# A change to a kernel

A Trainium2 kernel in Tile. Each change is traced through the code before it is run; then its result is given, and at the end why.

## The inputs

From the reference program:

~~~python
kernel_name = 'mk_seq_preln_d2_jaxref_r8_10c911'
~~~

The reference program's inputs, by name, type and shape:

~~~text
L0_attn_x: float32 [16, 512, 128]
L0_attn_Wq: float32 [128, 128]
L0_attn_Wk: float32 [128, 128]
L0_attn_Wv: float32 [128, 128]
L0_ffn_w_gate: int32 [384, 128]
L0_ffn_w_up: int32 [384, 128]
L0_ffn_w_down: int32 [128, 384]
L1_attn_mask: int32 [2, 256]
L1_attn_Wq: float32 [128, 128]
L1_attn_Wk: float32 [128, 128]
L1_attn_Wv: float32 [128, 128]
L1_attn_gq: float32 [8]
L1_attn_bq: float32 [8]
L1_attn_gk: float32 [8]
L1_attn_bk: float32 [8]
L1_attn_Wo: float32 [128, 128]
L1_attn_bo: float32 [128]
L1_ffn_norm_w: float32 [128]
L1_ffn_router_w: float32 [128, 8]
L1_ffn_w1: float32 [8, 128, 256]
L1_ffn_w3: float32 [8, 128, 256]
L1_ffn_w2: float32 [8, 256, 128]
~~~

## The kernel

This version passes the check below. Parts that the changes do not touch are left out, as marked.

~~~python
import math
from contextlib import ExitStack
from functools import partial
import concourse.bass as bass
import concourse.tile as tile
from concourse import mybir
from concourse.masks import make_identity
from concourse._compat import with_exitstack
F32 = mybir.dt.float32
I32 = mybir.dt.int32
BF16 = mybir.dt.bfloat16
F32R = mybir.dt.float32r
AF = mybir.ActivationFunctionType
ALU = mybir.AluOpType
AX = mybir.AxisListType
P = 128
H = 16
HD = 8
G = 4
SL = H // G
PAIRS = ((0, 1), (2, 3))
W = 32
QD = 4 * (HD - 1)
VW = 168
STEPS = 2 * 4
LAG = STEPS + 1
PERIOD = SL * STEPS
BEHIND = PERIOD + 40
PARTS = (1, 2, 4, 5)
RANKS = ("second", "first", "second_max", "second_mask", "second_end", "first_end", "times_v")
HELD = 2
NEG = -(2.0 ** 100)
LOWEST = -3.0e38
LN_EPS = 1e-5
RMS_EPS = 1e-6
TOPK_EPS = 1e-9
LOOPS = 2
TOP_K = 2
REST = 4
GROUPS = (2, 4, 4, 2, 2)
ALL = 2
class InOrder:
    def __init__(self, tc, engine):
        self.tc, self.engine, self.last = tc, engine, None
    def __getattr__(self, name):
        method = getattr(self.engine, name)
        def call(*args, **kwargs):
            ins = method(*args, **kwargs)
            if self.last is not None:
                self.tc.add_manual_dep(
                    ins.ins, self.last.ins.name,
                    mybir.DependencyInfo(mybir.DependencyClass.NoSync, mybir.DependencyReason.DATA), reason="order",
                )
            self.last = ins
            return ins
        return call
@with_exitstack
def kernel_body(
    ctx: ExitStack,
    tc: tile.TileContext,
    x: bass.AP,
    a0_wq: bass.AP,
    a0_wk: bass.AP,
    a0_wv: bass.AP,
    f0_gate: bass.AP,
    f0_up: bass.AP,
    f0_down: bass.AP,
    a1_wq: bass.AP,
    a1_wk: bass.AP,
    a1_wv: bass.AP,
    a1_gq: bass.AP,
    a1_bq: bass.AP,
    a1_gk: bass.AP,
    a1_bk: bass.AP,
    a1_wo: bass.AP,
    a1_bo: bass.AP,
    f1_norm: bass.AP,
    f1_router: bass.AP,
    f1_w1: bass.AP,
    f1_w3: bass.AP,
    f1_w2: bass.AP,
    out: bass.AP,
):
    nc = tc.nc
    B, S, D = x.shape
    NT = S // P
    HID = f0_gate.shape[0]
    NHC = HID // P
    E, _, F = f1_w1.shape
    NFC = F // P
    assert D == P and S == 512 and NT == 4 and NFC == 2
    const = ctx.enter_context(tc.tile_pool(name="const", bufs=1))
    wpool = ctx.enter_context(tc.tile_pool(name="wpool", bufs=1))
    pads = ctx.enter_context(tc.tile_pool(name="pads", bufs=1))
    xs = ctx.enter_context(tc.tile_pool(name="xs", bufs=2))
    work = ctx.enter_context(tc.tile_pool(name="work", bufs=2))
    small = ctx.enter_context(tc.tile_pool(name="small", bufs=2))
    dram = ctx.enter_context(tc.tile_pool(name="dram", bufs=1, space=bass.MemoryType.DRAM))
    ps_w = ctx.enter_context(tc.tile_pool(name="ps_w", bufs=6, space=bass.MemoryType.PSUM))
    ps_a = ctx.enter_context(tc.tile_pool(name="ps_a", bufs=2, space=bass.MemoryType.PSUM))
    def bank(name):
        return ps_w.tile([P, 512], F32, tag="bank", name=name)
    def acc_tile(name):
        return ps_a.tile([P, 512], F32, tag="acc", name=name)
    ident = const.tile([P, P], F32, name="ident")
    make_identity(nc, ident)
    mhalf = const.tile([P, NT], F32, name="mhalf")
    nc.gpsimd.memset(mhalf, -0.5)
    ones_r = const.tile([P, P], F32R, name="ones_r")
    nc.gpsimd.memset(ones_r.bitcast(F32), 1.0)
    ident_r = const.tile([P, P], F32R, name="ident_r")
    nc.vector.tensor_copy(ident_r, ident)
    ident_b = const.tile([P, P], BF16, name="ident_b")
    nc.vector.tensor_copy(ident_b, ident)
    later_f = work.tile([P, P], F32, tag="xn", name="later_f")
    nc.gpsimd.memset(later_f, 0.0)
    nc.gpsimd.affine_select(
        out=later_f, in_=later_f, pattern=[[-1, P]],
        compare_op=ALU.is_ge, fill=NEG, base=0, channel_multiplier=1,
    )
    mask = const.tile([P, S], BF16, name="mask")
# ... lines 122 to 124 left out
    tri = const.tile([P, P], F32, name="tri")
    nc.gpsimd.memset(tri, 1.0)
    nc.gpsimd.affine_select(
        out=tri, in_=tri, pattern=[[1, P]], compare_op=ALU.is_gt, fill=0.0, base=0, channel_multiplier=-1,
    )
    MAXB = max(GROUPS) * NT
    MAXT = TOP_K * MAXB + E - 1
    goes_on = const.tile([P, E, MAXB], F32, name="goes_on")
    nc.gpsimd.memset(goes_on, 1.0)
    nc.gpsimd.memset(goes_on[:, :, 0:1], 0.0)
    count_i = const.tile([1, MAXT], I32, name="count_i")
    nc.gpsimd.iota(count_i, pattern=[[1, MAXT]], base=0, channel_multiplier=0)
    count = const.tile([1, MAXT], F32, name="count")
    nc.vector.tensor_copy(count, count_i)
    halves_f = work.tile([P, P], F32, tag="xn", name="halves_f")
# ... lines 140 to 142 left out
    halves = const.tile([P, P], F32R, name="halves")
    nc.vector.tensor_copy(halves, halves_f)
    order = const.tile([P, E], F32, name="order")
# ... lines 146 to 148 left out
    x_first = xs.tile([P, NT, D], F32, tag="x0", name="x0_0")
    nc.sync.dma_start(x_first, x[0].rearrange("(t p) d -> p t d", p=P))
    def row(src, n, name):
        t = const.tile([P, n], F32, name=name)
        nc.scalar.dma_start(t, src.unsqueeze(0).to_broadcast([P, n]))
        return t
    def transposed(dst, blocks):
        for i in range(0, len(blocks), 4):
            part = blocks[i : i + 4]
            pt = bank("pt_w")
            for j, blk in enumerate(part):
                pe.transpose(pt[:, j * P : (j + 1) * P], blk, ident)
            dve.tensor_copy(dst[:, i * P : (i + len(part)) * P], pt[:, : len(part) * P])
            yield 0
    def attn_weights(t, ws, name):
        raw = work.tile([P, 4, D], F32, tag="e_c", name=f"raw_{name}", bufs=3)
        for i, w in enumerate(ws):
            nc.sync.dma_start(raw[:, i, :], w)
        yield from transposed(t, [raw[:, i, :] for i in range(len(ws))])
    def int_weights(t, w, nblk, name):
        raw = work.tile([P, nblk, P], I32, tag="e_c", name=f"rawi_{name}", bufs=3)
        nc.sync.dma_start(raw, w)
        yield 0
        fl = work.tile([P, nblk, P], F32, tag="e_c", name=f"rawf_{name}", bufs=3)
        dve.tensor_copy(fl, raw)
        dve.tensor_scalar(fl, fl, 1.0 / 127.0, None, ALU.mult)
        yield 0
        yield from transposed(t, [fl[:, i, :] for i in range(nblk)])
    w0T = wpool.tile([P, 3 * D], F32, name="wT_a0")
    for _ in attn_weights(w0T, [a0_wq, a0_wk, a0_wv], "a0"):
        pass
    wgT = wpool.tile([P, NHC * P], F32, name="wT_gate")
    wuT = wpool.tile([P, NHC * P], F32, name="wT_up")
    wdT = wpool.tile([P, NHC * P], F32, name="wT_down")
    w1T = wpool.tile([P, 4 * D], F32, name="wT_a1")
    def later_weights():
        yield from int_weights(wgT, f0_gate.rearrange("(c p) d -> p c d", p=P), NHC, "gate")
        yield from int_weights(wuT, f0_up.rearrange("(c p) d -> p c d", p=P), NHC, "up")
        yield from int_weights(wdT, f0_down.rearrange("d (c h) -> d c h", h=P), NHC, "down")
        yield from attn_weights(w1T, [a1_wq, a1_wk, a1_wv, a1_wo], "a1")
        w1_heads = w1T[:, : 2 * D].rearrange("p (h d) -> p h d", d=HD)
        w1_mean = small.tile([P, 2 * H], F32, tag="wmean", name="w1_mean", bufs=1)
        dve.tensor_reduce(w1_mean, w1_heads, AX.X, ALU.add)
        dve.scalar_tensor_tensor(
            w1_heads, w1_mean.unsqueeze(2).to_broadcast([P, 2 * H, HD]), -1.0 / HD, w1_heads, ALU.mult, ALU.add
        )
        yield 0
        for i, (g, b) in enumerate(((a1_gq, a1_bq), (a1_gk, a1_bk))):
            for dst, src in ((gains, g), (shifts, b)):
                r = row(src, HD, f"row_{i}_{dst is gains}")
                yield 0
                dve.tensor_copy(dst[:, i], r.unsqueeze(1).to_broadcast([P, H, HD]))
    bo_r = row(a1_bo, D, "bo_r")
    norm_r = row(f1_norm, D, "norm_r")
    gains = const.tile([P, 2, H, HD], F32, name="gains")
    shifts = const.tile([P, 2, H, HD], F32, name="shifts")
    router_sb = wpool.tile([P, E], F32, name="router_sb")
    nc.scalar.dma_start(router_sb, f1_router)
    WC = 2 * F + NFC * D
    wcat = dram.tile([E, P, WC], F32, name="wcat")
    sent = [dram.tile([MAXT * P, D], F32, name=f"sent{i}") for i in range(2)]
    back = [dram.tile([MAXT * P, D], F32, name=f"back{i}") for i in range(2)]
    def prepare_experts():
        nc.sync.dma_start(wcat[:, :, 0:F], f1_w1)
        nc.sync.dma_start(wcat[:, :, F : 2 * F], f1_w3)
        for c in range(NFC):
            nc.sync.dma_start(
                wcat[:, :, 2 * F + c * D : 2 * F + (c + 1) * D], f1_w2[:, c * P : (c + 1) * P, :]
            )
        zero = work.tile([P, 4, D], F32, tag="gath", name="zero", bufs=1)
        nc.vector.memset(zero, 0.0)
        for t in sent:
            for i in range(0, MAXT, 4):
                n = min(4, MAXT - i)
                nc.sync.dma_start(t[i * P : (i + n) * P, :].rearrange("(i p) d -> p i d", p=P), zero[:, :n, :])
    nkeep = [dram.tile([P, NT, D], F32, name=f"nkeep{b}") for b in range(B)]
    zkeep = [dram.tile([P, NT, D], F32, name=f"zkeep{b}") for b in range(B)]
    xkeep = [dram.tile([P, NT, D], F32, name=f"xkeep{b}") for b in range(B)]
    mps = [pads.tile([P, NT * G, W], F32, name=f"mpad{k}") for k in range(2)]
    for t in mps:
        nc.gpsimd.memset(t, 0.0)
    qk_pads = [pads.tile([P, 2, NT, H, W], F32, name=f"qk{i}") for i in range(2)]
    nc.gpsimd.memset(qk_pads[1][:, 0, :, :, QD:], 0.0)
    nc.gpsimd.memset(qk_pads[1][:, 1, :, :, QD:], 1.0)
    v_pads = [[pads.tile([P, NT, VW], F32, name=f"vpad{i}_{j}") for j in range(2)] for i in range(2)]
# ... lines 234 to 238 left out
    def rest(n=REST):
        for _ in range(n):
            yield 0
    def rsqrt(dst, src, eps):
        pool.tensor_scalar(dst, src, eps, None, ALU.add)
        pool.tensor_tensor(dst, dst, mhalf, ALU.pow)
    def layernorm(src, name, xn=None, tag="xn", bufs=2):
        st = small.tile([P, NT, 6], F32, tag="st", name=f"st_{name}")
        mv = small.tile([P, NT, 2], F32, tag="mv", name=f"mv_{name}")
# ... lines 248 to 254 left out
        rs = small.tile([P, NT], F32, tag="rs", name=f"rs_{name}")
        rsqrt(rs, mv[:, :, 1], LN_EPS)
        yield from rest(2)
        off = small.tile([P, NT], F32, tag="off", name=f"off_{name}")
        dve.scalar_tensor_tensor(off, mv[:, :, 0], -1.0, rs, ALU.mult, ALU.mult)
        yield 0
        if xn is None:
            xn = work.tile([P, NT, D], F32, tag=tag, name=f"{tag}_{name}", bufs=bufs)
# ... lines 263 to 269 left out
    def feature_major(src, name, tag, then=0, bufs=1):
        pt = bank(f"pt_{name}")
        for t in range(NT):
            pe.transpose(pt[:, t * P : (t + 1) * P], src[:, t, :], ident)
        xT = work.tile([P, S], F32, tag=tag, name=f"{tag}_{name}", bufs=bufs)
        act.copy(xT, pt)
        yield then
        return xT
    def project(xT, wT, i, name):
        out = bank(f"p{'qkv'[i]}_{name}")
        for t in range(NT):
            pe.matmul(
                out[:, t * P : (t + 1) * P], xT[:, t * P : (t + 1) * P], wT[:, i * D : (i + 1) * D],
                start=True, stop=True,
            )
        return out
    def put_v(v, vp):
        act.copy(
            vp[:, :, : H * (HD + 1)].rearrange("p t (h w) -> p t h w", w=HD + 1)[:, :, :, :HD],
            v.rearrange("p (t h d) -> p t h d", t=NT, d=HD),
        )
    def put_half(src, qk, i, low):
        n = src.shape[-1]
        cols = qk[:, i, :, :, : 4 * n].rearrange("p t h (a d c) -> p (t h) a d c", a=2, c=2)
        if i == 0:
            v = src.unsqueeze(3).to_broadcast([P, NT * H, n, 2])
            hi, lo = cols[:, :, 0], cols[:, :, 1]
        else:
            v = src.unsqueeze(2).to_broadcast([P, NT * H, 2, n])
            hi, lo = cols[:, :, :, :, 0], cols[:, :, :, :, 1]
        if low:
            dve.tensor_tensor(lo.bitcast(F32R), v, hi, ALU.subtract)
        else:
            act.copy(hi.bitcast(F32R), v)
    def flip(dst, src, stop=True):
        pe.matmul(dst, src.rearrange("p g w -> p (g w)").bitcast(F32R), ident_r, start=True, stop=stop)
    def by_head(bank_):
        return bank_.rearrange("p (r d) -> p r d", d=HD)
    def rsqrt_newton(y, x, n, name):
        t = small.tile([P, n], F32, tag="nwt", name=f"nwt_{name}", bufs=1)
        dve.tensor_scalar(t.bitcast(I32), x.bitcast(I32), 1, None, ALU.logical_shift_right)
        dve.tensor_scalar(y.bitcast(I32), t.bitcast(I32), -1.0, float(0x5F3759DF), ALU.mult, ALU.add)
        for _ in range(3):
            dve.scalar_tensor_tensor(t, x, -0.5, y, ALU.mult, ALU.mult)
            dve.tensor_tensor(t, t, y, ALU.mult)
            dve.scalar_tensor_tensor(y, t, 1.5, y, ALU.add, ALU.mult)
            yield 0
    plan, begins = {}, {}
    groups, x2s = {}, {}
    turned = {"a": 0, "c": 0}
    def at(slot, part, do, rank):
        plan.setdefault((slot, part), []).append((rank, do))
    def begin(slot, part, steps, end=None, n=None):
        begins.setdefault((slot, part), []).append((steps, end, n))
    def after(later, earlier):
        tc.add_manual_dep(
            later.ins, earlier.ins.name,
            mybir.DependencyInfo(mybir.DependencyClass.Sync, mybir.DependencyReason.DATA), reason="rows",
        )
    def attention(base, qk, vp, mp, o, causal, scale, stream, name):
        qkT, qmT, mx, acc, es, s1, s2 = {}, {}, {}, {}, {}, {}, {}
        part = 3 if causal else 0
        def turn(s):
            qkT[s] = work.tile([P, 2, S], F32R, tag=f"qkT_{stream}", name=f"qkT_{name}_{s}", bufs=3)
            for i in range(2):
                yield 0
                pt = bank(f"pqk_{name}_{s}_{i}")
                for t in range(NT):
                    flip(pt[:, t * P : (t + 1) * P], qk[:, i, t, s * G : (s + 1) * G])
                act.copy(qkT[s][:, i], pt)
            turned[stream] += 1
        def second(s, i):
            c, hs = i // 2, PAIRS[i % 2]
            q0 = c * P if causal else 0
            sc = s2[s, i] = [bank(f"s2_{name}_{s}_{i}_{j}")[:, : S - q0] for j in range(2)]
            for j, g in enumerate(hs):
                pe.matmul(
                    sc[j], qkT[s][g * W : (g + 1) * W, 1, c * P : (c + 1) * P],
                    qkT[s][g * W : (g + 1) * W, 0, q0:], start=True, stop=False,
                )
        def first(s, i):
            if i == 0:
                mx[s] = small.tile([P, NT, G], F32, tag=f"mx_{stream}", name=f"mx_{name}_{s}")
            t, hs = i // 2, PAIRS[i % 2]
            n = (t + 1) * P if causal else S
            sc = s1[s, i] = [bank(f"s1_{name}_{s}_{i}_{j}")[:, :n] for j in range(2)]
            for j, g in enumerate(hs):
                pe.matmul(
                    sc[j], qkT[s][g * W : (g + 1) * W, 0, t * P : (t + 1) * P],
                    qkT[s][g * W : (g + 1) * W, 1, :n], start=True, stop=True,
                )
        def second_max(s, i):
            for sc, g in zip(s2[s, i], PAIRS[i % 2]):
                pe.matmul(
                    sc, halves[g * W : (g + 1) * W, :], qmT[s][g * W : (g + 1) * W, :], start=False, stop=True
                )
        def second_mask(s, i):
            for sc in s2[s, i]:
                pe.matmul(sc[:, :P], later, ident_b, start=False, stop=True)
        def second_end(s, i):
            c, hs = i // 2, PAIRS[i % 2]
            sc = s2.pop((s, i))
            e = work.tile([P, 2, S], F32, tag=f"e_{stream}", name=f"e_{name}_{s}_{i}", bufs=3)
            for j, g in enumerate(hs):
                es[s, c, g] = e[:, j, : sc[j].shape[-1]]
                act.activation(es[s, c, g], sc[j], AF.Exp, scale=scale)
        def first_end(s, i):
            for g, sc in zip(PAIRS[i % 2], s1.pop((s, i))):
                top = mx[s][:, i // 2, g : g + 1]
                if causal:
                    n = sc.shape[-1]
                    masked = work.tile([P, S], F32, tag="masked", name=f"masked_{name}_{s}_{i}_{g}", bufs=1)
                    dve.tensor_tensor_reduce(
                        masked[:, :n], sc, mask[:, S - n :], 1.0, LOWEST, ALU.add, ALU.max, top
                    )
                else:
                    dve.tensor_reduce(top, sc, AX.X, ALU.max)
        def maxima(s):
# ... lines 388 to 404 left out
            qmT[s] = work.tile([P, S], F32R, tag=f"qmT_{stream}", name=f"qmT_{name}_{s}")
            act.copy(qmT[s], pm)
        def times_v(s, c):
            if c == 0:
                acc[s] = acc_tile(f"acc_{name}_{s}")
            q0 = c * P if causal else 0
            for g in range(G):
                v0 = (s * G + g) * (HD + 1)
                pe.matmul(
                    acc[s][g * W : (g + 1) * W, q0:], vp[:, c, v0 : v0 + W], es.pop((s, c, g)),
                    start=(c == 0), stop=(c == NT - 1),
                )
        def finish(s):
            yield 0
            oT = work.tile([P, S], F32, tag=f"oT_{stream}", name=f"oT_{name}_{s}", bufs=1)
# ... lines 420 to 422 left out
            for t in range(NT):
                pe.transpose(po[:, t * P : (t + 1) * P], oT[:, t * P : (t + 1) * P], ident)
            heads = po.rearrange("p (t g w) -> p (t g) w", g=G, w=W)
            rden = small.tile([P, NT * G], F32, tag=f"rden_{stream}", name=f"rden_{name}_{s}")
            dve.reciprocal(rden, heads[:, :, HD])
            dve.tensor_tensor(
                o()[:, :, s * G * HD : (s + 1) * G * HD].rearrange("p t (g d) -> p t g d", d=HD),
                heads[:, :, :HD].rearrange("p (t g) d -> p t g d", g=G),
                rden.rearrange("p (t g) -> p t g", g=G).unsqueeze(3).to_broadcast([P, NT, G, HD]),
                ALU.mult,
            )
        for s in range(SL):
            b0 = base + STEPS * s
            begin(b0 - 2, 0, turn(s))
            for i in range(STEPS):
                passes = [(second, b0 + LAG + i), (first, b0 + i)]
                passes += [(second_mask if causal else second_max, b0 + LAG + i)]
                passes += [(second_end, b0 + LAG + i), (first_end, b0 + i)]
                for do, slot in passes:
                    at(slot, part, partial(do, s, i), RANKS.index(do.__name__))
                if i % 2:
                    slot = b0 + LAG + i + (1 if causal else 0)
                    at(slot, 5, partial(times_v, s, i // 2), RANKS.index("times_v"))
            begin(b0 + STEPS - 1, part + 1, maxima(s))
            begin(b0 + LAG + STEPS + (1 if causal else 0), 0, finish(s))
    def front(b):
        base = PERIOD * b
        qk, vp = qk_pads[0], v_pads[0][b % 2]
        t = {} if b else {"x": x_first}
        def load():
            yield 0
            if not t:
                t["x"] = xs.tile([P, NT, D], F32, tag="x0", name=f"x0_{b}")
                nc.sync.dma_start(t["x"], x[b].rearrange("(t p) d -> p t d", p=P))
        def heads():
            yield 0
            xn, _, _ = yield from layernorm(t["x"], f"a{b}")
            xT = yield from feature_major(xn, f"a{b}", then=1, tag="xT_a", bufs=1)
            assert turned["a"] == SL * b
            q = by_head(project(xT, w0T, 0, f"a{b}"))
            put_half(q, qk, 0, False)
            yield 0
            put_half(q, qk, 0, True)
            k = by_head(project(xT, w0T, 1, f"a{b}"))
            put_half(k, qk, 1, False)
            yield -1
            put_half(k, qk, 1, True)
            put_v(project(xT, w0T, 2, f"a{b}"), vp)
            t["ready"] = True
        def o():
            if "o" not in t:
                t["o"] = work.tile([P, NT, D], F32, tag="o_a", name=f"o_a{b}", bufs=1)
            return t["o"]
        def forward():
            yield 0
            x1 = xs.tile([P, NT, D], F32, tag="x1", name=f"x1_{b}", bufs=1)
            pool.tensor_tensor(x1, t["x"], o(), ALU.add)
            yield from rest(3)
            xn, _, _ = yield from layernorm(x1, f"f{b}")
            xT = yield from feature_major(xn, f"f{b}", then=1, tag="xT_fc", bufs=1)
            hT = work.tile([P, 4, S], F32, tag="big", name=f"hT_{b}", bufs=1)
            for c in range(NHC):
                g = bank(f"fg_{b}_{c}")
                pe.matmul(g, wgT[:, c * P : (c + 1) * P], xT, start=True, stop=True)
                th = work.tile([P, S], F32, tag="th", name=f"th_{b}_{c}")
                act.activation(th, g, AF.Tanh, scale=0.5)
                yield 0
                u = bank(f"fu_{b}_{c}")
                pe.matmul(u, wuT[:, c * P : (c + 1) * P], xT, start=True, stop=True)
                dve.scalar_tensor_tensor(th, th, 1.0, g, ALU.add, ALU.mult)
                yield -1
                dve.tensor_tensor(hT[:, c, :], th, u, ALU.mult)
                yield 1
            po = bank(f"fo_{b}")
            for k in range(NT):
                for c in range(NHC):
                    pe.matmul(
                        po[:, k * P : (k + 1) * P], hT[:, c, k * P : (k + 1) * P],
                        wdT[:, c * P : (c + 1) * P], start=(c == 0), stop=(c == NHC - 1),
                    )
                yield 0 if k + 1 < NT else -1
            x2 = xs.tile([P, NT, D], F32, tag="x2", name=f"x2_{b}")
            dve.scalar_tensor_tensor(
                x2.rearrange("p t d -> p (t d)"), po, 0.5, x1.rearrange("p t d -> p (t d)"),
                ALU.mult, ALU.add,
            )
            x2s[b] = x2
        begin(base - 18, 0, load())
        begin(base - 13, 0, heads(), base - 3, 15)
        attention(base, qk, vp, mps[0], o, False, 1.0 / math.sqrt(D), "a", f"a{b}")
        begin(base + PERIOD + LAG + 2, 0, forward(), base + PERIOD + LAG + 16, 25)
    def middle(b):
        base = PERIOD * b + BEHIND
        qk, vp = qk_pads[1], v_pads[1][b % 2]
        t = {}
        def heads():
            yield 0
            xn, _, _ = yield from layernorm(x2s[b], f"c{b}")
            xT = yield from feature_major(xn, f"c{b}", tag="xT_fc", bufs=1)
            n = NT * H
            both = work.tile([P, 2, 2, n, HD], F32, tag="big", name=f"both_c{b}", bufs=1)
            sq, rows = both[:, 0], both[:, 1]
            for i in range(2):
                pj = project(xT, w1T, i, f"c{b}")
                act.activation(sq[:, i], by_head(pj), AF.Square)
                act.copy(rows[:, i], by_head(pj))
                yield 0
            put_v(project(xT, w1T, 2, f"c{b}"), vp)
            var = small.tile([P, 2 * n], F32, tag="lnv", name=f"lnv_c{b}", bufs=1)
            dve.tensor_reduce(var, sq.rearrange("p i r d -> p (i r) d"), AX.X, ALU.add)
            dve.tensor_scalar(var, var, 1.0 / HD, LN_EPS, ALU.mult, ALU.add)
            yield 0
            rs = small.tile([P, 2 * n], F32, tag="lnr", name=f"lnr_c{b}", bufs=1)
            yield from rsqrt_newton(rs, var, 2 * n, f"c{b}")
            assert turned["c"] == SL * b
            for i in (1, 0):
                dve.tensor_tensor(
                    rows[:, i], rows[:, i], rs[:, i * n : (i + 1) * n].unsqueeze(2).to_broadcast([P, n, HD]), ALU.mult
                )
                if i:
                    put_half(rows[:, 1, :, : HD - 1], qk, 1, False)
                yield 0
            q, kept = (v.rearrange("p (t h) d -> p t (h d)", t=NT) for v in (rows[:, 0], sq[:, 0]))
            gq, gk, bq, bk = (
                v[:, i].rearrange("p h d -> p (h d)").unsqueeze(1).to_broadcast([P, NT, D]) for v in (gains, shifts) for i in range(2)
            )
            pool.tensor_tensor(q, q, gq, ALU.mult)
            yield 0
            pool.tensor_tensor(q, q, bq, ALU.add)
            yield 0
            put_half(rows[:, 1, :, : HD - 1], qk, 1, True)
            pool.tensor_tensor(kept, q, bk, ALU.mult)
            yield from rest(2)
            shift = var[:, :n]
            dve.tensor_reduce(shift, sq[:, 0], AX.X, ALU.add)
            yield 0
            dve.tensor_tensor(q, q, gk, ALU.mult)
            q = sq[:, 1, :, : HD - 1]
            dve.tensor_tensor(
                q, rows[:, 0, :, : HD - 1], rows[:, 0, :, HD - 1 :].to_broadcast([P, n, HD - 1]), ALU.subtract
            )
            put_half(q, qk, 0, False)
            yield 0
            ends = qk[:, 0].rearrange("p t h w -> p (t h) w")
            dve.tensor_copy(ends[:, :, QD].bitcast(F32R), shift)
            dve.tensor_tensor(ends[:, :, QD + 1].bitcast(F32R), shift, ends[:, :, QD], ALU.subtract)
            yield 0
            put_half(q, qk, 0, True)
            t["ready"] = True
        def o():
            if "o" not in t:
                t["o"] = work.tile([P, NT, D], F32, tag="o_c", name=f"o_c{b}", bufs=1)
            return t["o"]
        def close():
            yield 0
            x2 = x2s.pop(b)
            pool.tensor_tensor(x2, x2, bo_r.unsqueeze(1).to_broadcast([P, NT, D]), ALU.add)
            yield 0
            oT = yield from feature_major(o(), f"o{b}", tag="xT_om", bufs=1)
            po = bank(f"ao_{b}")
            for k in range(NT):
                pe.matmul(
                    po[:, k * P : (k + 1) * P], oT[:, k * P : (k + 1) * P], w1T[:, 3 * D : 4 * D],
                    start=True, stop=True,
                )
            x3 = xs.tile([P, NT, D], F32, tag="x3", name=f"x3_{b}", bufs=1)
            dve.tensor_tensor(
                x3.rearrange("p t d -> p (t d)"), po, x2.rearrange("p t d -> p (t d)"), ALU.add
            )
            nc.sync.dma_start(xkeep[b], x3)
            yield 0
            if b >= B - ALL:
                z, mv, rs = yield from layernorm(x3, f"m{b}", tag="qmT_a")
                ss = small.tile([P, NT], F32, tag="ss", name=f"ss_m{b}")
                pool.tensor_tensor(ss, rs, rs, ALU.mult)
                pool.tensor_tensor(ss, ss, mv[:, :, 1], ALU.mult)
                yield 0
                yield from all_experts(b, z, ss)
                return
            i = next(i for i in range(len(GROUPS)) if b < sum(GROUPS[: i + 1]))
            if i not in groups:
                groups[i] = Group(i)
            z, mv, rs = yield from layernorm(x3, f"m{b}", x3)
            nc.sync.dma_start(zkeep[b], z)
            ss = small.tile([P, NT], F32, tag="ss", name=f"ss_m{b}")
            pool.tensor_tensor(ss, rs, rs, ALU.mult)
            pool.tensor_tensor(ss, ss, mv[:, :, 1], ALU.mult)
            zn = yield from normed(z, ss, f"m{b}_0", z)
            nc.sync.dma_start(nkeep[b], zn)
            yield from route(zn, groups[i], b - groups[i].first, f"m{b}_0", tag="xT_om", bufs=1)
            if b == sum(GROUPS[: i + 1]) - 1:
                running.append(i)
        begin(base - 13, 0, heads(), base - 3, 24)
        attention(base, qk, vp, mps[1], o, True, 1.0, "c", f"c{b}")
        start = base + PERIOD + LAG + 2
        if b < B - ALL:
            begin(start, 0, close(), start + 20, 26)
        else:
            begin(start, 0, close())
    class Group:
        def __init__(self, i):
            self.i = i
            self.first = sum(GROUPS[:i])
            self.n = GROUPS[i]
            self.blocks = self.n * NT
            self.tiles = TOP_K * self.blocks + E - 1
            self.loop(0)
        def loop(self, k):
            name = f"{self.i}_{k}"
            nb = self.blocks
            self.chosen = small.tile([P, TOP_K, E, MAXB], F32, tag="chosen", name=f"chosen_{name}")[:, :, :, :nb]
            self.cw = small.tile([P, TOP_K, MAXB], F32, tag="cw", name=f"cw_{name}", bufs=3)[:, :, :nb]
    class Unsorted:
        def __init__(self, name):
            self.chosen = small.tile([P, TOP_K, E, NT], F32, tag="chosen_u", name=f"chosen_{name}", bufs=1)
            self.cw = small.tile([P, TOP_K, NT], F32, tag="cw_u", name=f"cw_{name}", bufs=1)
        def weights(self):
            for i in range(TOP_K):
                dve.tensor_tensor(
                    self.chosen[:, i], self.chosen[:, i], self.cw[:, i].unsqueeze(1).to_broadcast([P, E, NT]), ALU.mult
                )
            dve.tensor_tensor(self.chosen[:, 0], self.chosen[:, 0], self.chosen[:, 1], ALU.add)
            return self.chosen[:, 0]
    def all_experts(b, z, ss):
        def fetch(e):
            w = work.tile([P, 2, S], F32R, tag="qkT_a", name=f"w_{name}_{e}", bufs=3)
            ws[e] = w.rearrange("p i s -> p (i s)").bitcast(F32)[:, :WC]
            nc.sync.dma_start(ws[e], wcat[e])
        def down(e):
            py = bank(f"py_{name}_{e}")
            for t in range(NT):
                for c in range(NFC):
                    pe.matmul(
                        py[:, t * P : (t + 1) * P], hs[e][:, c, t * P : (t + 1) * P],
                        ws[e][:, 2 * F + c * D : 2 * F + (c + 1) * D], start=(c == 0), stop=(c == NFC - 1),
                    )
            return py
        def add(e, py):
            for t in range(NT):
                dve.scalar_tensor_tensor(
                    z[:, t, :], py[:, t * P : (t + 1) * P], cw[:, e, t : t + 1], z[:, t, :], ALU.mult, ALU.add
                )
        for loop in range(LOOPS):
            name = f"u{b}_{loop}"
            ws, hs = {}, {}
            for e in range(2):
                fetch(e)
            if loop:
                ss = small.tile([P, NT], F32, tag="ss", name=f"ss_{name}")
                sq = work.tile([P, D], F32, tag="th", name=f"zsq_{name}")
                for t in range(NT):
                    act.activation(sq, z[:, t, :], AF.Square, accum_out=ss[:, t : t + 1])
                yield 0
                pool.tensor_scalar(ss, ss, 1.0 / D, None, ALU.mult)
            zn = yield from normed(z, ss, name)
            choice = Unsorted(name)
            zT = yield from route(zn, choice, 0, name, tag="oT_a", bufs=1)
            cw = choice.weights()
            yield 1
            u = py = None
            for e in range(E):
                hs[e] = work.tile([P, NFC, S], F32, tag="e_a", name=f"h_{name}_{e}", bufs=3)
                for c in range(NFC):
                    if u is not None:
                        dve.tensor_tensor(h, h, u, ALU.mult)
                    if py is not None:
                        add(e - 1, py)
                        py = None
                    h = hs[e][:, c]
                    g = bank(f"gg_{name}_{e}_{c}")
                    pe.matmul(g, ws[e][:, c * P : (c + 1) * P], zT, start=True, stop=True)
                    act.activation(h, g, AF.Tanh, scale=0.5)
                    yield 0
                    dve.scalar_tensor_tensor(h, h, 1.0, g, ALU.add, ALU.mult)
                    u = bank(f"gu_{name}_{e}_{c}")
                    pe.matmul(u, ws[e][:, F + c * P : F + (c + 1) * P], zT, start=True, stop=True)
                    if c == 0 and e:
                        yield 1
                        py = down(e - 1)
                        if e + 1 < E:
                            fetch(e + 1)
                        yield -1
                    else:
                        yield 0 if e + 1 < E or c == 0 else -1
            dve.tensor_tensor(h, h, u, ALU.mult)
            yield 0
            yield 1
            py = down(E - 1)
            yield -1
            add(E - 1, py)
            yield 0
        xold = work.tile([P, NT, D], F32, tag="o_a", name=f"xold_u{b}", bufs=1)
        nc.sync.dma_start(xold, xkeep[b])
        for t in range(NT):
            yield 0
            dve.tensor_tensor(z[:, t], xold[:, t], z[:, t], ALU.add)
            nc.sync.dma_start(out[b, t * P : (t + 1) * P, :], z[:, t])
    def normed(z, ss, name, zn=None):
        rsqrt(ss, ss, RMS_EPS)
        yield from rest(2)
        if zn is None:
            zn = work.tile([P, NT, D], F32, tag="zn", name=f"zn_{name}", bufs=1)
        for t in range(NT):
            dve.scalar_tensor_tensor(
                zn[:, t, :], z[:, t, :], ss[:, t : t + 1], norm_r, ALU.mult, ALU.mult
            )
            if t % 2:
                yield 0
        return zn
    def route(zn, grp, k, name, **place):
        zT = yield from feature_major(zn, name, **place)
        n = NT * E
        pl = bank(f"pl_{name}")
        for t in range(NT):
            pe.matmul(
                pl[:, t * E : (t + 1) * E], zT[:, t * P : (t + 1) * P], router_sb, start=True, stop=True
            )
        logits = pl[:, :n].rearrange("p (t e) -> p t e", e=E)
        stat = small.tile([P, 2, NT], F32, tag="stat", name=f"stat_{name}")
        dve.tensor_reduce(stat[:, 0], logits, AX.X, ALU.max)
        sc = small.tile([P, NT, E], F32, tag="score", name=f"score_{name}")
        dve.tensor_tensor(sc, logits, stat[:, 0].unsqueeze(2).to_broadcast([P, NT, E]), ALU.subtract)
        yield 0
        act.activation(sc, sc, AF.Exp)
        yield 0
        tot = small.tile([P, NT], F32, tag="tot", name=f"tot_{name}")
        dve.tensor_reduce(tot, sc, AX.X, ALU.add)
        dve.reciprocal(tot, tot)
        dve.tensor_tensor(sc, sc, tot.unsqueeze(2).to_broadcast([P, NT, E]), ALU.mult)
        yield 0
        place = small.tile([P, NT], F32, tag="place", name=f"place_{name}")
        for i in range(TOP_K):
            key = small.tile([P, NT, E], F32, tag="key", name=f"key_{name}_{i}")
            dst = grp.chosen[:, i, :, k * NT : (k + 1) * NT].rearrange("p e t -> p t e")
            dve.tensor_reduce(stat[:, i], sc, AX.X, ALU.max)
            dve.tensor_tensor(key, sc, stat[:, i].unsqueeze(2).to_broadcast([P, NT, E]), ALU.is_equal)
            dve.tensor_tensor(key, key, order.unsqueeze(1).to_broadcast([P, NT, E]), ALU.mult)
            dve.tensor_reduce(place, key, AX.X, ALU.max)
            dve.tensor_tensor(dst, key, place.unsqueeze(2).to_broadcast([P, NT, E]), ALU.is_equal)
            if i == 0:
                dve.scalar_tensor_tensor(sc, dst, -2.0, sc, ALU.mult, ALU.add)
            yield 0
        dve.scalar_tensor_tensor(tot, stat[:, 0], TOPK_EPS, stat[:, 1], ALU.add, ALU.add)
        dve.reciprocal(tot, tot)
        dve.scalar_tensor_tensor(
            grp.cw[:, :, k * NT : (k + 1) * NT], stat, 0.5,
            tot.unsqueeze(1).to_broadcast([P, TOP_K, NT]), ALU.mult, ALU.mult,
        )
        yield 0
        return zT
    running = []
    fetched = {loop: [] for loop in range(LOOPS)}
    def dispatch(grp, loop, dst, name):
        nb, n = grp.blocks, E * grp.blocks
        flat = small.tile([P, E * MAXB], F32, tag="flat", name=f"flat_{name}", bufs=1)[:, :n]
# ... lines 778 to 780 left out
        go = small.tile([P, E * MAXB], F32, tag="go", name=f"go_{name}", bufs=1)[:, :n]
# ... lines 782 to 785 left out
        upto = small.tile([P, E * MAXB], F32, tag="upto", name=f"upto_{name}", bufs=1)[:, :n]
# ... lines 787 to 789 left out
        ti = small.tile([P, E], I32, tag="ti", name=f"ti_{name}", bufs=1)
        tl = small.tile([P, 3, E], F32, tag="tl", name=f"tl_{name}", bufs=1)
# ... lines 792 to 806 left out
        picked = small.tile([P, TOP_K, E, MAXB], F32, tag="picked", name=f"picked_{name}", bufs=1)[:, :, :, :nb]
        for i in range(TOP_K):
            dve.tensor_tensor(picked[:, i], grp.chosen[:, i], upto3, ALU.mult)
        placef = small.tile([P, TOP_K, MAXB], F32, tag="placef", name=f"placef_{name}", bufs=1)[:, :, :nb]
        dve.tensor_reduce(placef, picked.rearrange("p k e j -> p k j e"), AX.X, ALU.add)
        places = small.tile([P, TOP_K, MAXB], I32, tag="places", name=f"places_{name}")
# ... lines 813 to 815 left out
        ends = small.tile([1, MAXT, E], F32, tag="ends", name=f"ends_{name}", bufs=1)[:, :nt]
# ... lines 817 to 820 left out
        ef = small.tile([1, MAXT], F32, tag="ef", name=f"ef_{name}", bufs=1)[:, :nt]
        dve.tensor_reduce(ef, ends, AX.X, ALU.add)
        owner = small.tile([1, MAXT], I32, tag="owner", name=f"owner_{name}")
# ... lines 824 to 826 left out
        grp.sends = []
        for k in range(grp.n):
            zn = work.tile([P, NT, D], F32, tag="znl", name=f"znl_{name}_{k}", bufs=1)
            nc.sync.dma_start(zn, nkeep[grp.first + k])
            yield from rest()
            for t in range(NT):
                for i in range(TOP_K):
                    j = k * NT + t
                    ins = pool.indirect_dma_start(
                        out=dst, out_offset=bass.IndirectOffsetOnAxis(ap=places[:, i, j : j + 1], axis=0),
                        in_=zn[:, t, :], in_offset=None,
                    )
                    tc.declare_no_dep(ins.ins, group=key, reason="rows apart")
                    tc.add_to_no_dep_group(key, ins.ins)
                    for load in fetched[loop]:
                        after(ins, load)
                    grp.sends.append(ins)
                    yield 0
        fetched[loop] = []
        grp.places, grp.owner = places, owner
    def tiles(grp, src, dst, loads, name):
        batches = [(q, min(4, grp.tiles - q)) for q in range(0, grp.tiles, 4)]
        def fetch_rows(q, n):
            rows = work.tile([P, 4, D], F32, tag="rows", name=f"rows_{name}_{q}")
            load = nc.sync.dma_start(
                rows[:, :n, :], src[q * P : (q + n) * P, :].rearrange("(i p) d -> p i d", p=P)
            )
            for ins in grp.sends:
                after(load, ins)
            loads.append(load)
            return rows
        def fetch(i):
            w = work.tile([P, WC], F32, tag="w", name=f"w_{name}_{i}", bufs=4)
            e = nc.sync.value_load(grp.owner[0:1, i : i + 1], min_val=0, max_val=E - 1)
            nc.sync.dma_start(w, wcat[bass.ds(e, 1), :, :].rearrange("e p c -> p (e c)"))
            ws[i] = w
# ... lines 863 to 867 left out
        for b, (q, n) in enumerate(batches):
# ... lines 869 to 871 left out
            rT = work.tile([P, S], F32, tag="rT", name=f"rT_{name}_{q}", bufs=1)
# ... lines 873 to 877 left out
            y = work.tile([P, 4, D], F32, tag="y", name=f"y_{name}_{q}", bufs=1)
            hs = []
            for i in range(n + 1):
                if i:
                    g, u = gu[:, :F], gu[:, F : 2 * F]
                    dve.scalar_tensor_tensor(h, h, 1.0, g, ALU.add, ALU.mult)
                    dve.tensor_tensor(h, h, u, ALU.mult)
                    hs.append(h)
                if i < n:
                    gu = bank(f"gu_{name}_{q}_{i}")
# ... lines 888 to 892 left out
                    h = work.tile([P, F], F32, tag="h", name=f"h_{name}_{q}_{i}", bufs=4)
# ... lines 894 to 912 left out
    def experts(grp):
        for loop in range(LOOPS):
            name = f"{grp.i}_{loop}"
            yield from dispatch(grp, loop, sent[loop], name)
            yield from rest()
            yield from tiles(grp, sent[loop], back[loop], fetched[loop], name)
            yield from rest()
            places, cw = grp.places, grp.cw
            if loop + 1 < LOOPS:
                grp.loop(loop + 1)
            for k in range(grp.n):
                b = grp.first + k
                z = work.tile([P, NT, D], F32, tag="z", name=f"z_{name}_{k}")
                nc.sync.dma_start(z, zkeep[b])
                got = work.tile([P, NT, TOP_K, D], F32, tag="gath", name=f"got_{name}_{k}", bufs=1)
                for t in range(NT):
                    for i in range(TOP_K):
                        j = k * NT + t
                        pool.indirect_dma_start(
                            out=got[:, t, i, :], out_offset=None, in_=back[loop][: grp.tiles * P, :],
                            in_offset=bass.IndirectOffsetOnAxis(ap=places[:, i, j : j + 1], axis=0),
                        )
                        yield 0
                yield from rest()
                for t in range(NT):
                    for i in range(TOP_K):
                        j = k * NT + t
                        dve.scalar_tensor_tensor(
                            z[:, t, :], got[:, t, i, :], cw[:, i, j : j + 1], z[:, t, :],
                            ALU.mult, ALU.add,
                        )
                    yield 0
                if loop + 1 < LOOPS:
                    nc.sync.dma_start(zkeep[b], z)
                    ss = small.tile([P, NT], F32, tag="ss", name=f"ss_{name}_{k}")
                    sq = work.tile([P, D], F32, tag="y", name=f"zsq_{name}_{k}", bufs=1)
                    for t in range(NT):
                        act.activation(sq, z[:, t, :], AF.Square, accum_out=ss[:, t : t + 1])
                    yield 0
                    pool.tensor_scalar(ss, ss, 1.0 / D, None, ALU.mult)
                    zn = yield from normed(z, ss, f"{name}_{k}")
                    nc.sync.dma_start(nkeep[b], zn)
                    yield from route(zn, grp, k, f"r{name}_{k}", tag="xT_r", bufs=1)
                else:
                    xold = work.tile([P, NT, D], F32, tag="znl", name=f"xold_{name}_{k}", bufs=1)
                    nc.sync.dma_start(xold, xkeep[b])
                    yield from rest()
                    pool.tensor_tensor(z, xold, z, ALU.add)
                    nc.sync.dma_start(out[b].rearrange("(t p) d -> p t d", p=P), z)
    def expert_steps(grp):
        dispatched = 6 + grp.n * (REST + TOP_K * NT)
        batches = (grp.tiles + 3) // 4
        mixed = grp.n * ((TOP_K + 1) * NT + REST)
        return LOOPS * (dispatched + 3 * REST + 9 * batches + mixed) + grp.n * (15 + REST)
    def prepare():
        yield 0
        prepare_experts()
    class Task:
        def __init__(self, steps, begin=None, end=None, n=None):
            self.steps, self.begin, self.end, self.n = steps, begin, end, n
            self.done = self.holds = 0
            self.change = next(steps)
        def step(self):
            nonlocal held
            if held + self.change > HELD:
                return None
            held += self.change
            self.holds += self.change
            self.done += 1
            self.change = next(self.steps, None)
            return self.change is not None
        def part(self, now):
            if self.end is not None and not self.holds:
                if self.done >= self.n * (now - self.begin) / (self.end - self.begin):
                    return None
            return self.step()
    begin(-5, 0, later_weights())
    begin(STEPS, 0, prepare())
    for b in range(B):
        middle(b)
        front(b)
    tasks, active, due, rate, held = [], None, 0.0, 0.0, 0
    last = max(slot for slot, _ in [*plan, *begins])
    slot = min(slot for slot, _ in begins) - 1
    while slot < last or tasks or active is not None or running:
        slot += 1
        for part in range(6):
            now = slot + part / 6
            tasks += [Task(steps, now, end, n) for steps, end, n in begins.get((slot, part), [])]
            for rank, do in sorted(plan.get((slot, part), ()), key=lambda entry: entry[0]):
                if rank < RANKS.index("times_v"):
                    do()
            if part in PARTS:
                tasks = [task for task in tasks if task.part(now) is not False]
                due = min(due + rate, 2.0)
                while due >= 1.0 and active is not None:
                    done = active.step()
                    if done is None:
                        break
                    due -= 1.0
                    if done is False:
                        active = None
                if active is None and running:
                    i = running.pop(0)
                    grp = groups.pop(i)
                    active, due = Task(experts(grp)), 0.0
                    rate = expert_steps(grp) / (len(PARTS) * PERIOD * (GROUPS + (1.3,))[i + 1])
            for rank, do in plan.get((slot, part), ()):
                if rank == RANKS.index("times_v"):
                    do()
    assert not groups
_INS = [
    "L0_attn_x", "L0_attn_Wq", "L0_attn_Wk", "L0_attn_Wv",
    "L0_ffn_w_gate", "L0_ffn_w_up", "L0_ffn_w_down",
    "L1_attn_Wq", "L1_attn_Wk", "L1_attn_Wv", "L1_attn_gq", "L1_attn_bq", "L1_attn_gk", "L1_attn_bk",
    "L1_attn_Wo", "L1_attn_bo",
    "L1_ffn_norm_w", "L1_ffn_router_w", "L1_ffn_w1", "L1_ffn_w3", "L1_ffn_w2",
]
def kernel(**inputs):
    import numpy as _np
    import concourse.bacc as _bacc
    import concourse.tile as _tile
    from concourse import mybir as _mybir
    from concourse.bass_utils import run_bass_kernel_spmd as _run
    nc = _bacc.Bacc("TRN2", target_bir_lowering=False, num_devices=1)
    arrays, args = {}, []
    for name in _INS:
        a = _np.ascontiguousarray(inputs[name])
        arrays[f"in_{name}_dram"] = a
        args.append(nc.dram_tensor(f"in_{name}_dram", a.shape, _mybir.dt.from_np(a.dtype), kind="ExternalInput").ap())
    shape = tuple(inputs["L0_attn_x"].shape)
    args.append(nc.dram_tensor("out_0_dram", shape, _mybir.dt.float32, kind="ExternalOutput").ap())
    with _tile.TileContext(nc) as tc:
        kernel_body(tc, *args)
    r = _run(nc, [arrays], core_ids=[0])
    return r.results[0]["out_0_dram"]
~~~

## The check

Each version is built for the chip and then run in the instruction-level simulator with its race detector on. The run must end, and the outputs must be finite and agree with the reference within bounds. A version can fail by a data race, a semaphore race, a deadlock, NaN or inf, wrong values, a read of memory that it has not written, or a refusal by the build. The simulator fills memory that was never written with NaN and refuses most reads of bytes that still belong to an earlier tile. Tile gives a tile its slot at its first write; tiles of one tag take their slots in the order in which the code first writes them, while other ready work may be reordered; a deadlock over slots is found when the kernel is built. The race detector takes semaphore waits and drains, with what follows from them, as order. Queue order serves between TensorE's matmuls and transposes, except in the row-tile case below; on another engine it does not order a compute instruction's write after an earlier compute instruction's read, whatever the distance. It also counts as data races, when nothing orders them, two engines on one PSUM bank and 32-partition quadrant, reads included; two matmuls from different row tiles of one tiling mode into one bank and quadrant; and two Pool instructions in which different Q7 cores both read or both write the same 16 partitions, the cores being counted from each operand's start partition. A wait on an engine's compute instruction covers its earlier compute instructions. Most reads of SBUF or PSUM bytes last written under another tensor's name are refused, padding included.

## Change 1, to the kernel above

~~~diff
--- before.py
+++ after.py
@@ -319,8 +319,8 @@
     turned = {"a": 0, "c": 0}
     def at(slot, part, do, rank):
         plan.setdefault((slot, part), []).append((rank, do))
-    def begin(slot, part, steps, end=None, n=None):
-        begins.setdefault((slot, part), []).append((steps, end, n))
+    def begin(slot, part, steps, end=None, n=None, ahead=0):
+        begins.setdefault((slot, part), []).append((steps, end, n, ahead))
     def after(later, earlier):
         tc.add_manual_dep(
             later.ins, earlier.ins.name,
@@ -507,10 +507,10 @@
                 ALU.mult, ALU.add,
             )
             x2s[b] = x2
-        begin(base - 18, 0, load())
-        begin(base - 13, 0, heads(), base - 3, 15)
+        begin(base - 20, 0, load())
+        begin(base - 16, 0, heads(), base - 3, 12)
         attention(base, qk, vp, mps[0], o, False, 1.0 / math.sqrt(D), "a", f"a{b}")
-        begin(base + PERIOD + LAG + 2, 0, forward(), base + PERIOD + LAG + 16, 25)
+        begin(base + PERIOD + LAG + 2, 0, forward(), base + PERIOD + LAG + 14, 26)
     def middle(b):
         base = PERIOD * b + BEHIND
         qk, vp = qk_pads[1], v_pads[1][b % 2]
@@ -612,11 +612,11 @@
             yield from route(zn, groups[i], b - groups[i].first, f"m{b}_0", tag="xT_om", bufs=1)
             if b == sum(GROUPS[: i + 1]) - 1:
                 running.append(i)
-        begin(base - 13, 0, heads(), base - 3, 24)
+        begin(base - 17, 0, heads(), base - 3, 25)
         attention(base, qk, vp, mps[1], o, True, 1.0, "c", f"c{b}")
         start = base + PERIOD + LAG + 2
         if b < B - ALL:
-            begin(start, 0, close(), start + 20, 26)
+            begin(start, 0, close(), start + 28, 18, 5)
         else:
             begin(start, 0, close())
     class Group:
@@ -674,7 +674,7 @@
                     act.activation(sq, z[:, t, :], AF.Square, accum_out=ss[:, t : t + 1])
                 yield 0
                 pool.tensor_scalar(ss, ss, 1.0 / D, None, ALU.mult)
-            zn = yield from normed(z, ss, name)
+            zn = yield from normed(z, ss, name, xs.tile([P, NT, D], F32, tag="x0", name=f"zn_{name}"))
             choice = Unsorted(name)
             zT = yield from route(zn, choice, 0, name, tag="oT_a", bufs=1)
             cw = choice.weights()
@@ -968,8 +968,8 @@
         yield 0
         prepare_experts()
     class Task:
-        def __init__(self, steps, begin=None, end=None, n=None):
-            self.steps, self.begin, self.end, self.n = steps, begin, end, n
+        def __init__(self, steps, begin, end, n, ahead):
+            self.steps, self.begin, self.end, self.n, self.ahead = steps, begin, end, n, ahead
             self.done = self.holds = 0
             self.change = next(steps)
         def step(self):
@@ -983,7 +983,7 @@
             return self.change is not None
         def part(self, now):
             if self.end is not None and not self.holds:
-                if self.done >= self.n * (now - self.begin) / (self.end - self.begin):
+                if self.done >= self.ahead + self.n * (now - self.begin) / (self.end - self.begin):
                     return None
             return self.step()
     begin(-5, 0, later_weights())
@@ -998,7 +998,7 @@
         slot += 1
         for part in range(6):
             now = slot + part / 6
-            tasks += [Task(steps, now, end, n) for steps, end, n in begins.get((slot, part), [])]
+            tasks += [Task(steps, now, *pace) for steps, *pace in begins.get((slot, part), [])]
             for rank, do in sorted(plan.get((slot, part), ()), key=lambda entry: entry[0]):
                 if rank < RANKS.index("times_v"):
                     do()
@@ -1015,7 +1015,7 @@
                 if active is None and running:
                     i = running.pop(0)
                     grp = groups.pop(i)
-                    active, due = Task(experts(grp)), 0.0
+                    active, due = Task(experts(grp), now, None, None, 0), 0.0
                     rate = expert_steps(grp) / (len(PARTS) * PERIOD * (GROUPS + (1.3,))[i + 1])
             for rank, do in plan.get((slot, part), ()):
                 if rank == RANKS.index("times_v"):
~~~

### Trace

1. Hunks in order.
 - `begin` stores a fourth field, `ahead`.
 - `load` moves to base-20. Front `heads` runs from base-16 to base-3 with n=12. `forward` spans 12 slots with n=26. These touch tags `x0`, `xn`, `st`/`mv`/`rs`/`off`, `xT_fc`, `big`, `x2`, and `qk_pads[0]`.
 - Middle `heads` runs from base-17 to base-3 with n=25 (`both`, `qk_pads[1]`). `close` spans 28 slots with n=18, ahead 5 (`x3`, `xT_om`, route tags).
 - `zn` in `all_experts` moves to pool `xs`, tag `x0`, two slots.
 - `Task` takes five arguments; both constructors and the pacing test change.

2. Does the plumbing fit? `begins` holds `(steps, end, n, ahead)`, and `for steps, *pace in` gives `Task(steps, now, end, n, ahead)`. The experts call passes `now, None, None, 0`. With `end` None, pacing is skipped. `begins` is otherwise used only by key. Consistent.

3. Step counts. Part of `layernorm` is left out; its printed yields are three. With eight in all, front `heads` has 1+8+1+2 = 12 steps and middle `heads` has 1+8+1+2+1+3+9 = 25, exactly the new n values. `close` comes to 23 = 18+5. Eight is therefore inferred from the constants.

4. Does `assert turned["a"] == SL * b` hold with earlier heads? The last `turn` of the previous block begins at base-32+24-2 = base-10. It is unpaced and adds only change 0, so it ends at base-10 part 2. In heads the assert runs in the step with done=9, which needs dt > 13·9/12 = 9.75, so not before base-6.25. It holds. The last step, done=11, falls near base-4, before `turn(0)` at base-2. The hold is released by unpaced steps.

5. Does `assert turned["c"] == SL * b` hold? It is in the step with done=15: dt > 14·15/25 = 8.4, base-8.6, against base-10 part 2. The final step needs dt > 13.44, base-3.56. Both are in order, and writes to `qk_pads[1]` come after the assert.

6. Is `x2s[b]` set when middle `heads` reads it? Heads starts at 32b+72-17 = base+55 (base of front b). Its first step, at part 1 (55.167), evaluates `layernorm(x2s[b], ...)`. `forward` starts at base+43, and step j needs dt > 0.4615·j unless it holds a bank. Steps run at parts 1, 2, 4 and 5, with NHC=3.
 - Yields: 1+3+8+1+9+4 = 26, so the last step is j=25.
 - j=12 (+1): dt 5.667, then 5.833, 6.167.
 - j=15: 7.167, 7.333, 7.667. j=18: 8.333, 8.667, 8.833. j=21: 9.833, 10.167, 10.333.
 - j=24: 10.667, still holding. Then j=25 at 10.833.
 The assignment lands at base+53.833, before the heads step. Forward entered `tasks` at slot 43 and heads at 55; even in one part the comprehension `[task for task in tasks if task.part(now) is not False]` visits forward first. It works with more than a slot of slack.

7. Can a refused hold delay j=21 from base+52.833 past base+54.167 and give a KeyError? That needs held = 2 at slot 22 (mod 32) part 1. Front heads hold around slot 25.75. Middle heads, `close`, `route` and `turn` yield no +1. `maxima` begins at slots 7, 15, 23 and 31, and `finish` at 17, 25, 1, 9 and 26, 2, 10, 18, so none starts at 22. `all_experts` starts at 563, after the last forward ends at 535. The only other holder is `tiles`, partly left out; a hold of one would still admit forward. Not closed by a printed line, but nothing printed breaks it.

8. Does `x0` keep two live tiles? `x0_b` is last read by `pool.tensor_tensor(x1, t["x"], o(), ALU.add)` at base+43 part 1. `x0_{b+2}` is loaded at base+64-20 = base+44 part 1. The reader is issued first. Block 1 loads at slot 12, into the second slot.

9. Does the new `zn` clash? B = 14+2 = 16, so the last `x0` is read at 480+43 = 523. `all_experts` starts at 448+72+43 = 563 and 595. Each loop writes all four blocks of `zn` in `normed` through `dve.scalar_tensor_tensor`, and `feature_major` transposes them under that name. Shape and dtype match `x0`. Tile waits for the old slot's readers, which come earlier in every stream. Tag `zn` survives for `experts`.

10. Do two slots suffice for `st`/`mv`/`rs`/`off` with three layernorms close together (base of b)? Front heads b+2 start at 48: `mv` near 50.3, `off` written at 53.67, last `rs` use at 55.67. Close b-2 starts at 51: with ahead 5, `mv` near 52.2, held until `pool.tensor_tensor(ss, ss, mv[:, :, 1], ALU.mult)` near 60.3. Middle heads start at 55: `mv` at 56.17, `rs` at 56.83. By then the front pair is finished, so two are live. The earlier forward's pair was finished near 48. No slot cycle.

11. `big`, `xT_fc`, `xn`: `hT` is last read at 53.67 and `both` is written after 55; the next `hT` is near base+81, after heads end at base+69. `xT_fc` and `xn` follow the same order, forward first. `x2_b` is read until base+115.67, and `x2_{b+2}` is written at 117.83.

12. The slower `close` ends near start+26.4, before the next at +32, so `x3` and `xT_om` with one slot are free again. Close b=13 ends near 558, before 563. Route tags have two slots: one route from close or all_experts, one from the active group. Group starts shift uniformly by about ten slots, and `chosen` keeps its order.

13. PSUM: between steps only holders keep a `bank`, still capped by `HELD`. No PSUM access bypasses Tile's tracking; the Trainium skill's bank-collision rule is met by tracked dependencies, and no matmul shape changes.

14. Weighing: no printed line gives a race, cycle or stale read. The riskiest new access is the read of `x2s[b]` at base+55 part 1, closed by forward's last step at base+53.833 provided `tiles` does not hold two; a miss there would be a build error. The riskiest new buffer, `zn` in `x0`, is closed by the last `x0` read at 523. The forecast is a pass.

Verdict before the run: it passes the check (chance of passing: 80 in 100).

### Result

The version passed the check. It also gave the right result on a Trainium2 chip.

## Why change 1 passed

A near version deadlocked:

~~~text
DeadlockException: Deadlock detected!
Tile w_u14_1_3_37771 (needed by I-37772, InstDMACopy from kernel.py::653) is waiting for a slot of tag 'qkT_a' of pool 'work' (bufs=3); all of that tag's slots are held by w_u14_1_0_37426, w_u14_1_1_37428, w_u14_1_2_37706.
Tile zn_4_0_1_37456 (needed by I-37457, InstTensorScalarPtr from kernel.py::50) is waiting for a slot of tag 'zn' of pool 'work' (bufs=1); all of that tag's slots are held by zn_u14_1_37453.
Tile z_4_1_1_38815 (needed by I-38816, InstDMACopy from kernel.py::929) is waiting for a slot of tag 'z' of pool 'work' (bufs=2); all of that tag's slots are held by z_4_0_1_37289, z_4_1_0_38712.
[cut]
~~~

From that version to this one:

~~~diff
--- before.py
+++ after.py
@@ -40,6 +40,4 @@
 GROUPS = (2, 4, 4, 2, 2)
 ALL = 2
-LOG=[]
-SLOT=[None]
 class InOrder:
     def __init__(self, tc, engine):
@@ -49,5 +47,4 @@
         def call(*args, **kwargs):
             ins = method(*args, **kwargs)
-            LOG.append((SLOT[0], type(self.engine).__name__, self.engine, name, args, kwargs))
             if self.last is not None:
                 self.tc.add_manual_dep(
@@ -678,5 +675,5 @@
                 yield 0
                 pool.tensor_scalar(ss, ss, 1.0 / D, None, ALU.mult)
-            zn = yield from normed(z, ss, name)
+            zn = yield from normed(z, ss, name, xs.tile([P, NT, D], F32, tag="x0", name=f"zn_{name}"))
             choice = Unsorted(name)
             zT = yield from route(zn, choice, 0, name, tag="oT_a", bufs=1)
@@ -1001,5 +998,4 @@
         slot += 1
         for part in range(6):
-            SLOT[0]=(slot,part)
             now = slot + part / 6
             tasks += [Task(steps, now, *pace) for steps, *pace in begins.get((slot, part), [])]
~~~

The easiest place to break was a normalised tile shared by two interleaved streams. `normed` writes two blocks, reaches `if t % 2: yield 0`, and writes the other two on a later step.

In the near version, `all_experts` and `experts` both took `zn` from a tag with `bufs=1`. The message has `zn_4_0_1_37456` waiting for `zn_u14_1_37453`. The ids leave room for two instructions between those tiles, which fits two blocks written before the yield. The binding of `dve` is left out, but the message gives I-37457 as `kernel.py::50`, which by the hunk header is `ins = method(*args, **kwargs)` in `InOrder`. So `InOrder` places that write ahead of the remaining `zn_u14_1` writes, which the same line of `normed` issues through `dve`. I-37457 needs the slot, the slot needs the transposes of all four blocks, and those need writes queued behind I-37457. The `w_u14_1_3` and `z_4_1_1` lines are likely consequences.

The rule comes from the code and the message: a stream must not wait, in an in-order queue, for a slot whose release needs later instructions of that queue. Passing `xs.tile([P, NT, D], F32, tag="x0", ...)` leaves `zn` to the single active `experts` stream, since `close` passes its own `z`. `x0` has two slots for two `all_experts` streams, and its last earlier read is issued at slot 523. The original kernel shared `zn` too; likely only its pacing kept the halves apart.

The trace in hindsight. The forecast was right. Step 9 decided the new buffer: the last `x0` read at 523 precedes its reuse. It did not see what the move prevents, a half-written `zn` tile holding the one slot that the other stream's write needs, nor count two `all_experts` streams against two slots. Step 14 did rank `zn` in `x0` as the riskiest new buffer, but only for the earlier `x0` reads.

Step 4: "falls near base-4" is false: done=9 runs at base-6.167, then holding steps are unpaced, so done=11 runs at base-5.667 (with eight `layernorm` steps). Step 9: "`all_experts` starts at 563 and 595" is false (step 7 repeats 563): `close` starts then, and enters it on its thirteenth step, at 566.167 and 598.167 (again with eight `layernorm` steps).

Steps 3 to 6 and 10 to 12 rest on left-out `layernorm` lines, step 7 on left-out lines of `tiles`, `maxima` and `finish`. The pass settles step 7's doubt: no KeyError arose.

To carry over. When pacing changes let generator streams interleave differently, check each single-slot tag that two streams write across a yield on an in-order engine. One stream's half-written tile can hold the slot that the other's queued write needs.
